# A change to a kernel

A Trainium2 kernel in raw Bass. Each change is traced through the code before it is run; then its result is given, and at the end why.

## The inputs

From the reference program:

~~~python
kernel_name = 'mk_gnn_resnorm_d4_gnn_r16_0a25a1'
~~~

The reference program's inputs, by name, type and shape:

~~~text
x: float32 [3125, 256]
src: int32 [53125]
dst: int32 [53125]
edge_type_3: int32 [53125]
edge_type_8: int32 [53125]
edge_weight: float32 [53125]
node_type_4: int32 [3125]
L0_gnn_W: float32 [256, 256]
L0_gnn_M: float32 [256, 256]
L1_gnn_W0: float32 [256, 256]
L1_gnn_al0: float32 [4, 64]
L1_gnn_ar0: float32 [4, 64]
L1_gnn_b0: float32 [256]
L1_gnn_W1: float32 [256, 256]
L1_gnn_al1: float32 [4, 64]
L1_gnn_ar1: float32 [4, 64]
L1_gnn_b1: float32 [256]
L2_gnn_W_Q: float32 [3, 4, 8, 32, 32]
L2_gnn_W_K: float32 [3, 4, 8, 32, 32]
L2_gnn_W_V: float32 [3, 4, 8, 32, 32]
L2_gnn_W_E: float32 [3, 3, 8, 32, 32]
L2_gnn_mu: float32 [3, 8, 3]
L2_gnn_Wo: float32 [3, 256, 256]
L2_gnn_bo: float32 [3, 256]
L2_gnn_ln1_g: float32 [3, 256]
L2_gnn_ln1_b: float32 [3, 256]
L2_gnn_ln2_g: float32 [3, 256]
L2_gnn_ln2_b: float32 [3, 256]
L2_gnn_w1: float32 [3, 256, 1024]
L2_gnn_b1: float32 [3, 1024]
L2_gnn_w2: float32 [3, 1024, 256]
L2_gnn_b2: float32 [3, 256]
L2_gnn_out_g: float32 [256]
L2_gnn_out_b: float32 [256]
L3_gnn_weight: float32 [8, 8192]
~~~

## The kernel

This version passes the check below. Parts that the changes do not touch are left out, as marked.

~~~python
from contextlib import ExitStack, contextmanager
import numpy as np
import concourse.bass as bass
from concourse import mybir
F32 = mybir.dt.float32
BF16 = mybir.dt.bfloat16
I32 = mybir.dt.int32
ALU = mybir.AluOpType
ACT = mybir.ActivationFunctionType
AX = mybir.AxisListType
P = 128
N = 3125
D = 256
E = 53125
T = -(-N // P)
NP = T * P
TAIL = N - (T - 1) * P
HD = 8
EP, EJ = 128, 416
RG, RP = 4, 104
SORT_J = 16
NSORT = EJ // SORT_J
EXTRA = EP * EJ - E
LASTCOL = EP - EXTRA
PAIRS = (E + 255 * T) // 256
PAIRS += -PAIRS % 8
CH = 2 * PAIRS
BODY = 8
NBODY = CH // BODY
HALF = NBODY // 2
WC = P // HD
# ... lines 32 to 44 stand in the diff
        self.idle = idle
        self.eng, self.sem, self.base, self.n, self.i, self.per = eng, sem, 0, 0, None, 0
    def do(self, ins):
        ins.then_inc(self.sem, 1)
        self.n += 1
        return self.n
    def wait(self, at=None):
        v = self.base + (self.n if at is None else at)
        self.eng.wait_ge(self.sem, v if self.i is None else self.i * self.per + v)
    def step(self, ins):
        self.do(ins)
        self.wait()
    def alone(self):
        self.eng.sem_inc(self.idle, 1)
# ... lines 59 to 67 left out
def build(nc, io):
    out = io["out"]
    rec = nc.dram_tensor("rec", ((CH + 1) * P, REC), F32, kind="Internal").ap()
    tab_y = nc.dram_tensor("tab_y", ((T + 1) * P, D), F32, kind="Internal").ap()
# ... lines 72 to 74 left out
    keep_i8 = nc.dram_tensor("keep_i8", (P, CH), I32, kind="Internal").ap()
    keep_w = nc.dram_tensor("keep_w", (P, CH), F32, kind="Internal").ap()
    lo_row = nc.dram_tensor("lo_row", (1, CH * P), BF16, kind="Internal").ap()
    tab_h = nc.dram_tensor("tab_h", (8 * NP, D), F32, kind="Internal").ap()
    outer = ExitStack()
    def keep(name, shape, dt=F32):
        return outer.enter_context(nc.sbuf_tensor(name, shape, dt))
    iota_row = keep("iota_row", [P, P])
    ident = keep("ident", [P, P])
# ... lines 84 to 86 left out
    X = keep("X", [P, T + 1, D])
    src_i = keep("src_i", [P, CH], I32)
    idx3_i = keep("idx3_i", [P, CH], I32)
    lo_s = keep("lo_s", [P, CH + 2 * BODY])
    tile_q = keep("tile_q", [1, PAIRS + 2], I32)
    H = keep("H", [P, T, D])
# ... lines 93 to 95 left out
    def stage():
        with nc.cleanup_on_exit():
            with ExitStack() as st:
                class S:
                    def sb(self, name, shape, dt=F32):
                        return st.enter_context(nc.sbuf_tensor(nc.make_name(name, True), shape, dt))
                    def ps(self, name, shape, dt=F32):
                        return st.enter_context(nc.psum_tensor(nc.make_name(name, True), shape, dt))
                    def sem(self, name):
                        return nc.alloc_semaphore(nc.make_name(name, True))
                yield S()
        nc.all_engine_barrier()
# ... lines 108 to 110 left out
            fn(i * 2 + 1, 1, i)
        if n % 2:
            fn(n - 1, 0, n // 2)
    def bc(ap, axis, n):
        v = ap.unsqueeze(axis)
        shape = list(v.shape)
# ... lines 117 to 123 stand in the diff
            @blk.gpsimd
            def _(e):
                nc.gpsimd.iota(io_i[:, :], pattern=[[1, P]], base=0, channel_multiplier=0).then_inc(s_i, 1)
                nc.gpsimd.iota(io_p[:, :], pattern=[[0, 1]], base=0, channel_multiplier=1).then_inc(s_i, 1)
                nc.gpsimd.memset(ident[:, :], 0.0).then_inc(s_z, 1)
                e.wait_ge(s_z, 1)
                nc.gpsimd.affine_select(out=ident[:, :], in_=ident[:, :], compare_op=ALU.not_equal, fill=1.0,
                                        base=0, pattern=[[-1, P]], channel_multiplier=1).then_inc(s_c, 1)
            @blk.vector
            def _(e):
# ... lines 134 to 153 stand in the diff
        R = skeep("R", [EP, EJ, REC])
        hi_c = skeep("hi_c", [EP, EJ])
        oh_hi = skeep("oh_hi", [EP, EJ, T], BF16)
        with stage() as s:
            rows_i = s.sb("rows_i", [RP, 4, RG * EP], I32)
            rows = s.sb("rows", [RP, 7, RG * EP])
# ... lines 160 to 170 stand in the diff
                        e.dma_start(to[0:RP - 1, (RG - 1) * EP:RG * EP],
                                    io[name][most:whole].rearrange("(p e) -> p e", p=RP - 1)).then_inc(s_in, 16)
# ... lines 173 to 181 stand in the diff
                @blk.vector
                def _(e):
                    L = Link(e, s_v)
                    nc.vector.memset(rows_i[:, :, (RG - 1) * EP:], -1).then_inc(s_fill, 1)
                    nc.vector.memset(rows[:, F_W, (RG - 1) * EP:], 0.0).then_inc(s_fill, 1)
                    nc.vector.memset(pad[:, :], 0.0).then_inc(s_p, 1)
                    e.wait_ge(s_p, 1)
                    nc.vector.memset(pad[:, :].rearrange("p (c f) -> p c f", f=REC)[:, :, F_LO:F_DST + 1], -1.0
                                     ).then_inc(s_p, 1)
                    L.do(nc.vector.memset(R[:, :, F_DST + 1:REC], 0.0))
                    e.wait_ge(s_in, 240)
                    L.do(nc.vector.tensor_copy(rows[:, F_SRC, :], rows_i[:, 0, :]))
                    L.do(nc.vector.tensor_copy(rows[:, F_DST, :], rows_i[:, 1, :]))
                    L.do(nc.vector.tensor_scalar(tmp_i[:, 0, :], rows_i[:, 1, :], 127, None, ALU.bitwise_and))
                    L.do(nc.vector.tensor_scalar(tmp_i[:, 1, :], rows_i[:, 1, :], 7, None, ALU.logical_shift_right))
                    L.wait()
# ... lines 198 to 202 left out
                    L.wait()
                    e.sem_inc(s_r, 1)
                    for f in range(7):
                        e.wait_ge(s_t, f + 1)
                        o = hi_c[:, :] if f == 6 else R[:, :, f]
                        L.do(nc.vector.tensor_copy(o, ptr[f][:, 0:EJ]))
                    L.wait()
# ... lines 210 to 212 left out
                def _(e):
                    e.wait_ge(s_r, 1)
                    for f in range(7):
                        for g in range(RG):
                            last = nc.tensor.transpose(ptr[f][:, g * RP:(g + 1) * RP],
                                                       rows[:, f, g * EP:(g + 1) * EP], ident[0:RP, 0:RP])
                        last.then_inc(s_t, 1)
# ... lines 220 to 228 left out
                def _(e):
                    e.sem_inc(s_m, 2)
                    def step(u, par, i):
                        e.wait_ge(s_m, u + 1)
                        nc.vector.tensor_tensor(oh[:, par, :, :], bc(iota_row[0:EP, :], 1, SORT_J),
                                                bc(R[:, bass.ds(u * SORT_J, SORT_J), F_LO], 2, P), ALU.is_equal
                                                ).then_inc(s_o, 1)
                    steps(e, NSORT, step)
                @blk.tensor
                def _(e):
                    def step(u, par, i):
                        e.wait_ge(s_o, u + 1)
                        e.wait_ge(s_e, u + 1)
                        for k in range(SORT_J):
                            last = nc.tensor.matmul(pc[par][:, k * T:(k + 1) * T], oh[:, par, k, :],
                                                    oh_hi[:, bass.ds(u * SORT_J + k, 1), :].rearrange("p a t -> p (a t)"),
                                                    start=True, stop=True)
                        last.then_inc(s_m, 1)
                    steps(e, NSORT, step)
                @blk.scalar
                def _(e):
                    e.sem_inc(s_e, 2)
                    def step(u, par, i):
                        e.wait_ge(s_m, u + 3)
                        nc.scalar.copy(cnt[:, :, bass.ds(u * SORT_J, SORT_J)],
                                       pc[par][:, 0:SORT_J * T].rearrange("p (j t) -> p t j", t=T)).then_inc(s_e, 1)
                    steps(e, NSORT, step)
        with stage() as s:
# ... lines 257 to 267 left out
            s_v, s_u, s_t, s_m = (s.sem(n) for n in ("v", "u", "t", "m"))
            with nc.Block() as blk:
                @blk.gpsimd
                def _(e):
                    nc.gpsimd.memset(upper[:, :], 1.0).then_inc(s_u, 1)
                    nc.gpsimd.memset(ones[:, :], 1.0).then_inc(s_u, 1)
                    nc.gpsimd.iota(q_i[:, :], pattern=[[1, PAIRS]], base=0, channel_multiplier=0).then_inc(s_u, 1)
                    e.wait_ge(s_u, 3)
                    nc.gpsimd.affine_select(out=upper[:, :], in_=upper[:, :], compare_op=ALU.is_gt, fill=0.0,
                                            base=0, pattern=[[1, P]], channel_multiplier=-1).then_inc(s_u, 1)
                @blk.tensor
                def _(e):
                    e.wait_ge(s_u, 4)
                    e.wait_ge(s_t, 1)
                    nc.tensor.matmul(pt[:, 0:T], upper[:, :], tot[:, :], start=True, stop=True)
                    nc.tensor.matmul(pt[:, T:2 * T], ones[:, :], tot[:, :], start=True, stop=True).then_inc(s_m, 1)
# ... lines 284 to 309 left out
        with stage() as s:
# ... lines 311 to 331 left out
            py = s.ps("py", [P, 512])
            pw = s.ps("pw", [P, 512])
            pty = s.ps("pty", [P, 512])
            s_tri, s_o, s_t, s_a, s_l, s_v, s_f, s_r, s_go, s_out = (
                s.sem(n) for n in ("tri", "o", "t", "a", "l", "v", "f", "r", "go", "out"))
            s_w, s_xt, s_xe, s_py, s_pw, s_ey, s_ew, s_ti, s_tz, s_tr, s_tt, s_ab = (
                s.sem(n) for n in ("w", "xt", "xe", "py", "pw", "ey", "ew", "ti", "tz", "tr", "tt", "ab"))
            s_d = [s.sem("d0"), s.sem("d1")]
            s_yo = [s.sem("yo0"), s.sem("yo1")]
            with nc.Block() as blk:
                @blk.sync
                def _(e):
                    def load(u):
                        if u >= 2:
                            e.wait_ge(s_f, u - 1)
                        n = SORT_J * EP if u < NSORT - 1 else SORT_J * EP - EXTRA
                        e.dma_start(drow[:, u % 2, :, :].rearrange("p j e -> p (j e)")[:, 0:n],
                                    io["dst"][u * SORT_J * EP:u * SORT_J * EP + n].unsqueeze(0)
                                    .to_broadcast([EP, n])).then_inc(s_d[u % 2], 16)
# ... lines 351 to 406 left out
                def _(e):
                    def rows(t):
# ... lines 409 to 433 left out
                def _(e):
# ... lines 435 to 437 left out
                    for u in range(NSORT):
# ... lines 439 to 450 left out
                        e.wait_ge(s_d[u % 2], u // 2 * 16 + 16)
# ... lines 452 to 454 left out
                        e.wait_ge(s_l, u + 1)
# ... lines 456 to 458 left out
                        e.sem_inc(s_f, 1)
# ... lines 460 to 462 left out
                        nc.vector.tensor_tensor(slot[:, j0:j0 + SORT_J], spos[:, :], same[:, :], ALU.add).then_inc(s_r, 1)
                    e.wait_ge(s_r, NSORT)
                @blk.gpsimd
                def _(e):
# ... lines 467 to 472 left out
                    nc.gpsimd.affine_select(out=beyond[:, :], in_=beyond[:, :], compare_op=ALU.is_gt, fill=float(CH * P),
                                            base=LASTCOL, pattern=[[0, 1]], channel_multiplier=-1).then_inc(s_tri, 1)
                    for u in range(NSORT):
                        e.wait_ge(s_r, u + 1)
                        e.sem_inc(s_go, 1)
                        for j in range(u * SORT_J, (u + 1) * SORT_J):
                            nc.gpsimd.indirect_dma_start(
                                out=rec, out_offset=bass.IndirectOffsetOnAxis(ap=slot[:, j:j + 1], axis=0),
                                in_=R[:, j, :], in_offset=None).then_inc(s_out, 16)
                    e.wait_ge(s_out, 16 * EJ)
    acc = keep("acc", [P, T, W8])
    pen = keep("pen", [P, NW, P + 1], BF16)
    link = keep("link", [P, NW, 2 * LH], BF16)
    mine = keep("mine", [P, HD // 2, 2])
# ... lines 487 to 591 stand in the diff
            skip_runtime_bounds_check_because="they come from a minimum with T - 1")
        return vals
    def order(text):
        return [(x[0], int(x[1:] or 0)) for x in text.split()]
    ORDER_V_DOTS = order("S0 W0 R0 t S1 A0 A1 W1 R1 S2 A2 A3 W2 R2 S3 A4 A5 W3 R3 A6 D1 A7 D2 D3")
# ... lines 597 to 599 left out
    def attend(Qs, heads, row, at_k, idx, table, scratch):
# ... lines 601 to 603 left out
        RW, LOB = 2, 3
        NQ, NPR = WC // 4, WC // 2
        with stage() as s:
# ... lines 607 to 619 left out
            gr = s.sb("gr", [1, HD])
            pq = [s.ps(f"pq{k}", [P, 4 * D]) for k in range(2)]
            pp = [s.ps(f"pp{k}", [P, 512]) for k in range(2)]
# ... lines 623 to 625 left out
            (s_go, s_oh, s_ev, s_q, s_mul, s_red, s_T1, s_G, s_Gm, s_eg, s_sub, s_exp, s_T4, s_T5, s_fac, s_ex, s_m, s_pp,
             s_acc, s_d, s_ma, s_ab, s_ac) = (s.sem(n) for n in (
                 "go", "oh", "ev", "q", "mul", "red", "T1", "G", "Gm", "eg", "sub", "exp", "T4", "T5", "fac", "ex", "m", "pp",
                 "acc", "d", "ma", "ab", "ac"))
            s_g = [[s.sem(f"g{b}{q}") for q in range(NQ)] for b in range(RW)]
            s_lo = [s.sem(f"lo{k}") for k in range(LOB)]
            with nc.Block() as blk:
                @blk.sync
                def _(e):
                    for k in range(2 * NW):
                        if k >= LOB:
                            e.wait_ge(s_q, 2 * (k - LOB + 1))
                        e.dma_start(oht[:, k % LOB, :], lo_row[:, k * NHALF:(k + 1) * NHALF].to_broadcast([P, NHALF])
                                    ).then_inc(s_lo[k % LOB], 16)
                @blk.gpsimd
                def _(e):
                    for w in range(NW):
                        for q in range(NQ):
                            if w >= RW:
                                e.wait_ge(s_pp, (w + 2 - RW) * NPR + (2 * q + 2))
                                e.sem_inc(s_go, 1)
                            for c in range(4 * q, 4 * q + 4):
                                nc.gpsimd.indirect_dma_start(
                                    out=ring[:, w % RW, c, :], out_offset=None, in_=table,
                                    in_offset=bass.IndirectOffsetOnAxis(ap=idx[:, w * WC + c:w * WC + c + 1], axis=0)
                                    ).then_inc(s_g[w % RW][q], 16)
# ... lines 652 to 724 left out
                def _(e):
# ... lines 726 to 732 left out
                    def rows(w, h):
# ... lines 734 to 757 left out
                def _(e):
# ... lines 759 to 768 left out
                    two = lambda a: a.rearrange("p (h c) -> p h c", h=2)
# ... lines 770 to 832 left out
                    def weigh(w, q):
# ... lines 834 to 837 left out
                        nc.vector.tensor_tensor(v, v, bc(ex, 3, D // heads), ALU.mult).then_inc(s_m, 1)
                    def add(w, tl, p):
                        if p == 0:
                            M.wait()
# ... lines 842 to 844 left out
                        nc.vector.tensor_tensor(a, a, pp[p % 2][:, 0:W8], ALU.add).then_inc(s_acc, 1)
# ... lines 846 to 866 left out
                    tl = tiles(NW - 1)
                    rescale(NW - 1, tl)
                    for q in range(NQ):
                        weigh(NW - 1, q)
                        if q:
                            add(NW - 1, tl, 2 * q - 2)
                            add(NW - 1, tl, 2 * q - 1)
                    add(NW - 1, tl, NPR - 2)
                    add(NW - 1, tl, NPR - 1)
# ... lines 876 to 888 stand in the diff
                    for b in range(RB):
                        fn(i * RB + b, b, i)
# ... lines 891 to 898 stand in the diff
                            e.wait_ge(s_p, p + 1)
                            e.sem_inc(s_go, 1)
                        for c in range(2):
                            nc.gpsimd.indirect_dma_start(
                                out=ring[:, b, k, c, :], out_offset=None, in_=table,
                                in_offset=bass.IndirectOffsetOnAxis(ap=idx[:, 2 * p + c:2 * p + c + 1], axis=0)
# ... lines 905 to 910 stand in the diff
                        for k in range(BP):
                            bank = pp[b % 2 * BP + k]
                            e.wait_ge(s_g[b][k], i * 32 + 32)
                            e.wait_ge(s_v, u * BP + (k + 1))
                            for c in range(2):
                                last = nc.tensor.matmul(bank[:, 0:D], oh[:, b, 2 * k + c, :],
                                                        ring[:, b, k, c, :], start=(c == 0), stop=(c == 1))
                            last.then_inc(s_p, 1)
# ... lines 919 to 924 stand in the diff
                                                        bias=lo_s[:, bass.ds(u * BODY + c, 1)])
                        last.then_inc(s_ab, 1)
                        e.wait_ge(s_p, u * BP + BP)
                        e.wait_ge(s_ab, u + 1)
                        if w_s is None:
                            nc.scalar.activation(oh[:, b, :, :], ab[:, b % 2, :, :], ACT.Relu, scale=-1.0, bias=1.0).then_inc(s_oh, 1)
                        else:
                            nc.scalar.activation(ab[:, b % 2, :, :], ab[:, b % 2, :, :], ACT.Relu, scale=-1.0, bias=1.0
                                                 ).then_inc(s_rl, 1)
                            e.wait_ge(s_rl, u + 1)
                            for c in range(BODY):
                                last = nc.scalar.activation(oh[:, b, c, :], ab[:, b % 2, c, :], ACT.Copy,
                                                            scale=w_s[:, bass.ds(u * BODY + c, 1)])
                            last.then_inc(s_oh, 1)
# ... lines 939 to 944 stand in the diff
                        for k in range(BP):
                            e.wait_ge(s_p, u * BP + (k + 1 + RB * BP))
                            e.wait_ge(s_v, u * BP + (k + 2 * BP))
                            a = acc[:, bass.ds(tl[k], 1), 0:D].rearrange("p a d -> p (a d)")
                            nc.vector.tensor_tensor(a, a, pp[b % 2 * BP + k][:, 0:D], ALU.add).then_inc(s_v, 1)
                    bodies(e, NBODY, step)
                    e.wait_ge(s_v, PAIRS + 2 * BP)
    KT = 5
    assert T % KT == 0 and NSORT == T + 1
    mv = keep("mv", [P, T, 2])
    WZ = D + 2 * HD
    def z_stage(first, name, b, Qs):
        src = X if first else H
        ok = lambda t: 0 <= t < T
        with stage() as s:
# ... lines 960 to 965 left out
            s_o = [s.sem(f"o{k}") for k in range(3)]
# ... lines 967 to 972 left out
                sb_ = s.sb("sb", [P, 4, D])
# ... lines 974 to 977 left out
            (s_w, s_ww, s_v, s_va, s_sq, s_rs, s_x, s_t, s_xe, s_m, s_z, s_er, s_bb, s_sb, s_y, s_z0, s_ez) = (s.sem(n) for n in (
                "w", "ww", "v", "va", "sq", "rs", "x", "t", "xe", "m", "z", "er", "bb", "sb", "y", "z0", "ez"))
            with nc.Block() as blk:
# ... lines 981 to 994 left out
                def _(e):
                    if not first:
                        e.wait_ge(s_bb, 16)
                    for t in range(T + 4):
                        if not first and ok(t):
                            if t >= 4:
                                e.wait_ge(s_y, t - 3)
                            nc.gpsimd.tensor_tensor(sb_[:, t % 4, :], X[:, t, :], bb[:, :], ALU.add).then_inc(s_sb, 1)
                        if ok(t - 4):
                            e.wait_ge(s_va if first else s_y, t - 3)
                            nc.gpsimd.memset(acc[:, t - 4, :], 0.0)
# ... lines 1006 to 1027 left out
                def _(e):
                    for u in range(-1, T + 4):
# ... lines 1030 to 1033 left out
                        if not first and ok(t):
                            e.wait_ge(s_y, t + 1)
# ... lines 1036 to 1039 left out
                        if ok(t):
                            e.wait_ge(s_t, t + 1)
                            if t >= 2:
                                e.wait_ge(s_m, t - 1)
                            nc.scalar.copy(xT[:, t % 2, :], px[t % 2][:, 0:D]).then_inc(s_xe, 1)
                        t = u - 3
                        if ok(t):
# ... lines 1047 to 1049 left out
                            nc.scalar.copy(zs[:, t % 3, :], po[t % 2][:, 0:W8]).then_inc(s_z, 1)
                            nc.scalar.copy(er[:, t, :], po[t % 2][:, W8:WZ]).then_inc(s_er, 1)
                @blk.vector
                def _(e):
                    L = Link(e, s_v)
                    if not first:
                        L.step(nc.vector.tensor_scalar(r[:, :, :], acc[:, 0:T, D:W8], 0.5, None, ALU.max))
                        L.step(nc.vector.reciprocal(r[:, :, :], r[:, :, :]))
# ... lines 1058 to 1065 stand in the diff
                            if ok(t):
                                e.wait_ge(s_sq, t + 1)
                                nc.vector.reciprocal(rs[:, t:t + 1], rs[:, t:t + 1]).then_inc(s_rs, 1)
                                e.wait_ge(s_rs, t + 1)
                                e.wait_ge(s_va, t + 1)
                                nc.vector.tensor_scalar(X[:, t, :], X[:, t, :], mv[:, t, 0:1], rs[:, t:t + 1],
                                                        ALU.subtract, ALU.mult).then_inc(s_x, 1)
                        else:
                            t = u + 1
                            if ok(t):
                                e.wait_ge(s_sb, t + 1)
                                L.do(nc.vector.tensor_tensor(Y[:, t % 3, :].rearrange("p (h x) -> p h x", h=4),
                                                             acc[:, t, 0:D].rearrange("p (h x) -> p h x", h=4),
                                                             bc(r[:, t, 0:4], 2, D // 4), ALU.mult))
# ... lines 1080 to 1082 left out
                            if ok(t) or ok(u):
                                L.wait()
                            if ok(t):
                                nc.vector.tensor_tensor(Y[:, t % 3, :], Y[:, t % 3, :], sb_[:, t % 4, :], ALU.add).then_inc(s_y, 1)
                            if ok(u):
                                nc.vector.scalar_tensor_tensor(H[:, u, :], Z[:, u % 3, :], -1.0, Y[:, u % 3, :], ALU.add, ALU.add
                                                               ).then_inc(s_x, 1)
                        if u == 1:
                            e.wait_ge(s_w, 48)
# ... lines 1092 to 1096 left out
                            e.sem_inc(s_ww, 1)
# ... lines 1098 to 1115 left out
    def dense_stage(l, nxt, Qs=None):
        front, end = l is not None, nxt is None
        with stage() as s:
# ... lines 1119 to 1121 left out
            s_v, s_xm, s_f, s_xt, s_gm, s_kv, s_q, s_h, s_z = (s.sem(n) for n in (
                "v", "xm", "f", "xt", "gm", "kv", "q", "h", "z"))
            s_sq = s.sem("sq")
            if front:
# ... lines 1126 to 1129 left out
                rows = s.sb("rows", [P, 8, D])
# ... lines 1131 to 1145 left out
            else:
# ... lines 1147 to 1149 left out
                sb_ = s.sb("sb", [P, 4, D])
# ... lines 1151 to 1153 left out
                s_x, s_kx, s_bb, s_sb, s_y, s_z0, s_ez, s_va = (s.sem(n) for n in ("x", "kx", "bb", "sb", "y", "z0", "ez", "va"))
            if not end:
# ... lines 1156 to 1165 left out
                s_wp, s_wq, s_mu, s_t, s_e2, s_m2, s_wt = (s.sem(n) for n in ("wp", "wq", "mu", "t", "e2", "m2", "wt"))
                s_o = [s.sem("o0"), s.sem("o1")]
                pt, po = tail[0], tail[1:4]
            else:
# ... lines 1170 to 1173 left out
                s_kx, s_w3, s_x, s_x3, s_y, s_fx, s_xx, s_g3, s_cd, s_ca = (
# ... lines 1175 to 1187 left out
            with nc.Block() as blk:
# ... lines 1189 to 1517 left out
                def _(e):
                    L = Link(e, s_v)
                    def N(t):
# ... lines 1521 to 1662 left out
    def gnn3():
        with ExitStack() as es:
            idx8_i = es.enter_context(nc.sbuf_tensor("idx8_i", [P, CH], I32))
            w_s = es.enter_context(nc.sbuf_tensor("w_s", [P, CH + 2 * BODY], F32))
            with stage() as s:
                s_l = s.sem("l")
                with nc.Block() as blk:
                    @blk.vector
                    def _(e):
                        nc.vector.memset(w_s[:, CH:], 0.0)
                    @blk.sync
                    def _(e):
                        e.dma_start(idx8_i[:, :], keep_i8).then_inc(s_l, 16)
                        e.dma_start(w_s[:, 0:CH], keep_w).then_inc(s_l, 16)
                        e.wait_ge(s_l, 32)
            sum_edges(idx8_i, tab_h, w_s)
        with stage() as s:
            st = s.sb("st", [P, T, 6])
            rs = s.sb("rs", [P, T])
            s_v, s_a, s_va, s_sq, s_x, s_o = (s.sem(n) for n in ("v", "a", "va", "sq", "x", "o"))
            NG = T // KT
            with nc.Block() as blk:
                @blk.sync
                def _(e):
                    for g in range(NG):
                        e.wait_ge(s_x, KT * g + KT)
                        if g < NG - 1:
                            e.dma_start(out[g * KT * P:(g + 1) * KT * P, :].rearrange("(t p) d -> p t d", p=P),
                                        X[:, g * KT:(g + 1) * KT, :]).then_inc(s_o, 16)
                        else:
                            e.dma_start(out[g * KT * P:(T - 1) * P, :].rearrange("(t p) d -> p t d", p=P),
                                        X[:, g * KT:T - 1, :]).then_inc(s_o, 16)
                            e.dma_start(out[(T - 1) * P:N, :], X[0:TAIL, T - 1, :]).then_inc(s_o, 16)
                    e.wait_ge(s_o, 16 * (NG + 1))
                @blk.scalar
                def _(e):
                    for g in range(NG):
                        e.wait_ge(s_va, KT * g + KT)
                        nc.scalar.activation(rs[:, g * KT:(g + 1) * KT], mv[:, g * KT:(g + 1) * KT, 1], ACT.Sqrt, bias=eps_c[:, :]
                                             ).then_inc(s_sq, 1)
                @blk.vector
                def _(e):
                    L = Link(e, s_v)
                    def sums(g):
                        ts = slice(g * KT, (g + 1) * KT)
                        nc.vector.tensor_tensor(X[:, ts, :], X[:, ts, :], acc[:, ts, 0:D], ALU.add).then_inc(s_a, 1)
                    def measure(g):
# ... lines 1710 to 1712 left out
                        L.wait()
                        for t in range(g * KT, (g + 1) * KT):
                            nc.vector.bn_aggr(mv[:, t, :], st[:, t, :]).then_inc(s_va, 1)
                    def apply(g):
# ... lines 1717 to 1719 left out
                        for t in range(g * KT, (g + 1) * KT):
                            nc.vector.tensor_scalar(X[:, t, :], X[:, t, :], mv[:, t, 0:1], rs[:, t:t + 1],
                                                    ALU.subtract, ALU.mult).then_inc(s_x, 1)
                    sums(0)
                    sums(1)
                    for g in range(NG):
                        measure(g)
                        if g + 2 < NG:
                            sums(g + 2)
# ... lines 1729 to 1735 stand in the diff
    outer.close()
_INS = ["x", "src", "dst", "edge_type_3", "edge_type_8", "edge_weight", "node_type_4", "L0_gnn_W", "L0_gnn_M",
        "L1_gnn_W0", "L1_gnn_al0", "L1_gnn_ar0", "L1_gnn_b0", "L1_gnn_W1", "L1_gnn_al1", "L1_gnn_ar1", "L1_gnn_b1",
        "L2_gnn_W_Q", "L2_gnn_W_K", "L2_gnn_W_V", "L2_gnn_W_E", "L2_gnn_mu", "L2_gnn_Wo", "L2_gnn_bo",
        "L2_gnn_ln1_g", "L2_gnn_ln1_b", "L2_gnn_ln2_g", "L2_gnn_ln2_b", "L2_gnn_w1", "L2_gnn_b1", "L2_gnn_w2",
        "L2_gnn_b2", "L2_gnn_out_g", "L2_gnn_out_b", "L3_gnn_weight"]
def kernel(**inputs):
# ... lines 1743 to 1745 left out
    arrays, io = {}, {}
    for name in _INS:
        a = np.ascontiguousarray(inputs[name])
        arrays[f"in_{name}"] = a
        io[name] = nc.dram_tensor(f"in_{name}", a.shape, mybir.dt.from_np(a.dtype), kind="ExternalInput").ap()
    io["out"] = nc.dram_tensor("out_0", (N, D), F32, kind="ExternalOutput").ap()
# ... lines 1752 to 1754 left out
~~~

## The check

Each version is built for the chip and then run in the instruction-level simulator with its race detector on. The run must end, and the outputs must be finite and agree with the reference within bounds. A version can fail by a data race, a semaphore race, a deadlock, NaN or inf, wrong values, a read of memory that it has not written, or a refusal by the build. The simulator fills memory that was never written with NaN and refuses most reads of bytes that still belong to an earlier tile. The race detector takes semaphore waits and drains, with what follows from them, as order. Queue order serves between TensorE's matmuls and transposes, except in the row-tile case below; on another engine it does not order a compute instruction's write after an earlier compute instruction's read, whatever the distance. It also counts as data races, when nothing orders them, two engines on one PSUM bank and 32-partition quadrant, reads included; two matmuls from different row tiles of one tiling mode into one bank and quadrant; and two Pool instructions in which different Q7 cores both read or both write the same 16 partitions, the cores being counted from each operand's start partition. A wait on an engine's compute instruction covers its earlier compute instructions. Most reads of SBUF or PSUM bytes last written under another tensor's name are refused, padding included.

## Change 1, to the kernel above

~~~diff
--- before.py
+++ after.py
@@ -32,13 +32,14 @@
 NW = CH // WC
 REC = 8
 F_SRC, F_I3, F_I8, F_W, F_LO, F_DST = range(6)
-LG, LP = 4, CH // 4
+LG = 4
+LN = [min(P, CH - g * P) for g in range(LG)]
 BIG = 1e30
 EPS = 1e-5
 W8 = D + HD
 LH = 2 * WC + 2
 NHALF = WC // 2 * P
-assert CH % WC == 0 and NW % 2 == 1 and NBODY % 2 == 0 and CH % LG == 0 and 0 < EXTRA < EP and NSORT % 2 == 0 and CH <= 512
+assert CH % WC == 0 and NW % 2 == 1 and NBODY % 2 == 0 and 0 < LN[-1] and 0 < EXTRA < EP and NSORT % 2 == 0 and CH <= 512
 assert EJ == RG * RP and EJ % SORT_J == 0
 class Link:
     def __init__(self, eng, sem, idle=None):
@@ -117,7 +118,7 @@
         shape[axis] = n
         return v.to_broadcast(shape)
     with stage() as s:
-        s_x, s_c, s_z, s_i = s.sem("x"), s.sem("c"), s.sem("z"), s.sem("i")
+        s_c, s_z, s_i = s.sem("c"), s.sem("z"), s.sem("i")
         io_i = s.sb("io_i", [P, P], I32)
         io_p = s.sb("io_p", [P, 1], I32)
         with nc.Block() as blk:
@@ -134,20 +135,12 @@
                 nc.vector.memset(eps_c[:, :], EPS)
                 nc.vector.memset(tile_q[:, PAIRS:], 0)
                 nc.vector.memset(lo_s[:, CH:], -1.0)
-                nc.vector.memset(X[:, T - 1:, :], 0.0).then_inc(s_x, 1)
+                nc.vector.memset(X[:, T - 1:, :], 0.0)
                 e.wait_ge(s_i, 2)
                 nc.vector.tensor_copy(part_c[:, :], io_p[:, :])
                 nc.vector.tensor_copy(iota_row[:, :], io_i[:, :])
                 e.wait_ge(s_c, 1)
                 nc.vector.tensor_copy(ident_b[:, :], ident[:, :])
-            @blk.sync
-            def _(e):
-                s_d = s.sem("d")
-                e.dma_start(X[:, 0:T - 1, :], io["x"][0:(T - 1) * P, :].rearrange("(t p) d -> p t d", p=P)
-                            ).then_inc(s_d, 16)
-                e.wait_ge(s_x, 1)
-                e.dma_start(X[0:TAIL, T - 1, :], io["x"][(T - 1) * P:N, :]).then_inc(s_d, 16)
-                e.wait_ge(s_d, 32)
     with ExitStack() as sorting:
         def skeep(name, shape, dt=F32):
             return sorting.enter_context(nc.sbuf_tensor(name, shape, dt))
@@ -160,11 +153,26 @@
             tmp_i = s.sb("tmp_i", [RP, 2, RG * EP], I32)
             pad = s.sb("pad", [P, CH * REC])
             ptr = [s.ps(f"ptr{k}", [EP, 512]) for k in range(7)]
-            s_in, s_p, s_r, s_v, s_t, s_pad, s_fill = (s.sem(n) for n in ("in", "p", "r", "v", "t", "pad", "fill"))
+            s_in, s_p, s_r, s_v, s_t, s_pad, s_fill, s_d = (s.sem(n) for n in ("in", "p", "r", "v", "t", "pad", "fill", "d"))
+            most, whole = (RG - 1) * RP * EP, (EJ - 1) * EP
             with nc.Block() as blk:
+                @blk.scalar
+                def _(e):
+                    e.wait_ge(s_fill, 2)
+                    for to, name in ((rows_i[:, 2, :], "edge_type_3"), (rows_i[:, 3, :], "edge_type_8"), (rows[:, F_W, :], "edge_weight")):
+                        e.dma_start(to[:, 0:(RG - 1) * EP].rearrange("p (g e) -> p g e", g=RG - 1),
+                                    io[name][0:most].rearrange("(g p e) -> p g e", g=RG - 1, p=RP)).then_inc(s_in, 16)
+                        e.dma_start(to[0:RP - 1, (RG - 1) * EP:RG * EP],
+                                    io[name][most:whole].rearrange("(p e) -> p e", p=RP - 1)).then_inc(s_in, 16)
+                        e.dma_start(to[RP - 1:RP, (RG - 1) * EP:(RG - 1) * EP + LASTCOL],
+                                    io[name][whole:E].unsqueeze(0)).then_inc(s_in, 16)
+                    e.wait_ge(s_in, 240)
+                    e.dma_start(X[:, 0:T - 1, :], io["x"][0:(T - 1) * P, :].rearrange("(t p) d -> p t d", p=P)
+                                ).then_inc(s_d, 16)
+                    e.dma_start(X[0:TAIL, T - 1, :], io["x"][(T - 1) * P:N, :]).then_inc(s_d, 16)
+                    e.wait_ge(s_d, 32)
                 @blk.sync
                 def _(e):
-                    most, whole = (RG - 1) * RP * EP, (EJ - 1) * EP
                     def load(to, name):
                         e.dma_start(to[:, 0:(RG - 1) * EP].rearrange("p (g e) -> p g e", g=RG - 1),
                                     io[name][0:most].rearrange("(g p e) -> p g e", g=RG - 1, p=RP)).then_inc(s_in, 16)
@@ -173,9 +181,8 @@
                         e.dma_start(to[RP - 1:RP, (RG - 1) * EP:(RG - 1) * EP + LASTCOL],
                                     io[name][whole:E].unsqueeze(0)).then_inc(s_in, 16)
                     e.wait_ge(s_fill, 2)
-                    for k, name in enumerate(("src", "dst", "edge_type_3", "edge_type_8")):
-                        load(rows_i[:, k, :], name)
-                    load(rows[:, F_W, :], "edge_weight")
+                    load(rows_i[:, 0, :], "src")
+                    load(rows_i[:, 1, :], "dst")
                     e.wait_ge(s_p, 2)
                     e.dma_start(rec[0:CH * P, :].rearrange("(p c) f -> p (c f)", p=P), pad[:, :]).then_inc(s_pad, 16)
                     e.wait_ge(s_pad, 16)
@@ -487,105 +494,6 @@
     one_r = keep("one_r", [1, P])
     neg_r = keep("neg_r", [1, HD])
     one_c = keep("one_c", [P, 1])
-    with stage() as s:
-        rt = s.sb("rt", [LP, LG, P * REC])
-        dstc = s.sb("dstc", [P, CH])
-        idx8_c = s.sb("idx8_c", [P, CH], I32)
-        w_c = s.sb("w_c", [P, CH])
-        dsth = s.sb("dsth", [P, NW, HD, WC])
-        grp = s.sb("grp", [P, NW, P])
-        lastd = s.sb("lastd", [1, CH])
-        conn = s.sb("conn", [1, CH])
-        single = s.sb("single", [1, CH])
-        row_l = s.sb("row_l", [1, NW, 2, LH], BF16)
-        ones_r = s.sb("ones_r", [1, P], BF16)
-        lo_b = s.sb("lo_b", [LP, LG, P], BF16)
-        ptr = [s.ps(f"ptr{k}", [P, 512]) for k in range(8)]
-        s_in, s_t, s_v, s_x, s_g, s_y, s_r, s_l, s_b, s_lo = (s.sem(n) for n in ("in", "t", "v", "x", "g", "y", "r", "l", "b", "lo"))
-        banks = -(-NW // 4)
-        LW = 7
-        parts = -(-NW // LW)
-        with nc.Block() as blk:
-            @blk.sync
-            def _(e):
-                e.dma_start(rt[:, :, :], rec[0:CH * P, :].rearrange("(g p e) f -> p g (e f)", g=LG, p=LP)).then_inc(s_in, 16)
-                e.wait_ge(s_lo, 1)
-                e.dma_start(lo_row.rearrange("o (g p e) -> p (o g) e", g=LG, p=LP), lo_b[:, :, :]).then_inc(s_r, 16)
-                e.wait_ge(s_y, 1)
-                e.dma_start(keep_i8, idx8_c[:, :]).then_inc(s_r, 16)
-                e.dma_start(keep_w, w_c[:, :]).then_inc(s_r, 16)
-                e.dma_start(lastd[:, :], dstc[P - 1:P, :]).then_inc(s_r, 16)
-                e.wait_ge(s_r, 64)
-            @blk.scalar
-            def _(e):
-                e.wait_ge(s_in, 16)
-                nc.scalar.copy(lo_b[:, :, :], rt[:, :, :].rearrange("p g (e f) -> p g e f", f=REC)[:, :, :, F_LO]).then_inc(s_lo, 1)
-            @blk.tensor
-            def _(e):
-                e.wait_ge(s_in, 16)
-                for f in range(6):
-                    for g in range(LG):
-                        last = nc.tensor.transpose(ptr[f][:, g * LP:(g + 1) * LP],
-                                                   rt[:, g, :].rearrange("p (e f) -> p f e", f=REC)[:, f, :],
-                                                   ident[0:LP, 0:LP])
-                    last.then_inc(s_t, 1)
-                e.wait_ge(s_x, 1)
-                for w in range(NW):
-                    last = nc.tensor.transpose(ptr[w // 4][:, (w % 4) * P:(w % 4 + 1) * P],
-                                               dsth[:, w, :, :].rearrange("p h c -> p (h c)"), ident[:, :])
-                    if w % 4 == 3 or w == NW - 1:
-                        last.then_inc(s_g, 1)
-                e.wait_ge(s_l, 1)
-                for k in range(parts):
-                    n = min(LW, NW - LW * k)
-                    nc.tensor.matmul(ptr[k][:, 0:n * 2 * LH], ones_r[:, :],
-                                     row_l[:, LW * k:LW * k + n, :, :].rearrange("o w h e -> o (w h e)"), start=True, stop=True
-                                     ).then_inc(s_b, 1)
-            @blk.gpsimd
-            def _(e):
-                nc.gpsimd.memset(acc[:, :, :], 0.0)
-            @blk.vector
-            def _(e):
-                L = Link(e, s_v)
-                L.do(nc.vector.memset(pen[:, :, :], 0.0))
-                L.do(nc.vector.memset(row_l[:, :, :, :], -BIG))
-                L.do(nc.vector.memset(ones_r[:, :], 1.0))
-                L.do(nc.vector.memset(one_r[:, :], 1.0))
-                L.do(nc.vector.memset(neg_r[:, :], -1.0))
-                L.do(nc.vector.memset(one_c[:, :], 1.0))
-                L.step(nc.vector.memset(mine[:, :, :], 0.0))
-                for k in range(HD // 2):
-                    L.do(nc.vector.memset(mine[32 * k:32 * k + 1, k, :], 1.0))
-                L.do(nc.vector.memset(conn[:, :], 1.0))
-                for f, o in enumerate((src_i, idx3_i, idx8_c, w_c, lo_s, dstc)):
-                    e.wait_ge(s_t, f + 1)
-                    L.do(nc.vector.tensor_copy(o[:, 0:CH], ptr[f][:, 0:CH]))
-                L.wait()
-                e.sem_inc(s_y, 1)
-                L.step(nc.vector.tensor_copy(dsth[:, :, :, :], bc(dstc[:, :].rearrange("p (w c) -> p w c", c=WC), 2, HD)))
-                e.sem_inc(s_x, 1)
-                for k in range(banks):
-                    n = min(4, NW - 4 * k)
-                    e.wait_ge(s_g, k + 1)
-                    L.do(nc.vector.tensor_copy(grp[:, 4 * k:4 * k + n, :].rearrange("p w e -> p (w e)"), ptr[k][:, 0:n * P]))
-                L.wait()
-                L.step(nc.vector.tensor_tensor(pen[:, :, 1:P], grp[:, :, 0:P - 1], grp[:, :, 1:P], ALU.not_equal))
-                L.do(nc.vector.tensor_scalar(pen[:, :, 1:P], pen[:, :, 1:P], -BIG, None, ALU.mult))
-                e.wait_ge(s_r, 64)
-                L.do(nc.vector.tensor_tensor(conn[:, 1:CH], lastd[:, 0:CH - 1], dstc[0:1, 1:CH], ALU.not_equal))
-                L.do(nc.vector.tensor_tensor(single[:, :], lastd[:, :], dstc[0:1, :], ALU.not_equal))
-                L.wait()
-                for k in range(2):
-                    at = row_l[:, :, k, 1:LH - 1].rearrange("o w (c two) -> o w c two", two=2)
-                    for n, v in ((0, conn), (1, single)):
-                        L.do(nc.vector.tensor_scalar(at[:, :, :, n], v[:, :].rearrange("o (w c) -> o w c", c=WC), -BIG, None, ALU.mult))
-                L.wait()
-                e.sem_inc(s_l, 1)
-                for k in range(parts):
-                    n = min(LW, NW - LW * k)
-                    e.wait_ge(s_b, k + 1)
-                    L.do(nc.vector.tensor_copy(link[:, LW * k:LW * k + n, :].rearrange("p w e -> p (w e)"), ptr[k][:, 0:n * 2 * LH]))
-                L.wait()
     def tiles_of(e_type, u):
         _, vals = nc.values_load_multi_w_load_instructions(
             tile_q[0:1, bass.ds(u * (BODY // 2), BODY // 2)], engines=[e_type], min_val=0, max_val=T - 1,
@@ -876,13 +784,32 @@
                     e.wait_ge(s_acc, NW * NPR + 2)
     RB = 4
     BP = BODY // 2
-    def sum_edges(idx, table, w_s=None):
+    def sum_edges(idx, table, w_s=None, sort=False):
         with stage() as s:
             ring = s.sb("ring", [P, RB, BP, 2, D])
             oh = s.sb("oh", [P, RB, BODY, P])
             ab = s.sb("ab", [P, 2, BODY, P], BF16)
             pp = [s.ps(f"pp{k}", [P, 512]) for k in range(2 * BP)]
             s_oh, s_p, s_v, s_ab, s_rl, s_go = (s.sem(n) for n in ("oh", "p", "v", "ab", "rl", "go"))
+            if sort:
+                rt = s.sb("rt", [P, LG, P * REC])
+                dstc = s.sb("dstc", [P, CH])
+                idx8_c = s.sb("idx8_c", [P, CH], I32)
+                w_c = s.sb("w_c", [P, CH])
+                dsth = s.sb("dsth", [P, NW, HD, WC])
+                change = s.sb("change", [P, P])
+                lastd = s.sb("lastd", [1, CH])
+                conn = s.sb("conn", [1, CH])
+                single = s.sb("single", [1, CH])
+                row_l = s.sb("row_l", [1, NW, 2, LH], BF16)
+                ones_r = s.sb("ones_r", [1, P], BF16)
+                lo_b = s.sb("lo_b", [P, LG, P], BF16)
+                s_in, s_t, s_w, s_x, s_gr, s_y, s_r, s_l, s_b, s_lo, s_src, s_los, s_h = (s.sem(n) for n in (
+                    "in", "t", "w", "x", "gr", "y", "r", "l", "b", "lo", "src", "los", "h"))
+                banks = -(-NW // 4)
+                LW = 7
+                parts = -(-NW // LW)
+                cut = (LG - 1) * P
             s_g = [[s.sem(f"g{b}{k}") for k in range(BP)] for b in range(RB)]
             def bodies(e, n, fn):
                 with e.Fori(0, n // RB) as i:
@@ -891,8 +818,27 @@
                 for u in range(n - n % RB, n):
                     fn(u, u % RB, u // RB)
             with nc.Block() as blk:
+                if sort:
+                    @blk.sync
+                    def _(e):
+                        e.dma_start(rt[:, 0:LG - 1, :], rec[0:cut * P, :].rearrange("(g p e) f -> p g (e f)", g=LG - 1, p=P)
+                                    ).then_inc(s_in, 16)
+                        e.dma_start(rt[0:LN[-1], LG - 1, :], rec[cut * P:CH * P, :].rearrange("(p e) f -> p (e f)", e=P)
+                                    ).then_inc(s_in, 16)
+                        e.wait_ge(s_lo, 1)
+                        e.dma_start(lo_row[:, 0:cut * P].rearrange("o (g p e) -> p (o g) e", g=LG - 1, p=P), lo_b[:, 0:LG - 1, :]
+                                    ).then_inc(s_r, 16)
+                        e.dma_start(lo_row[:, cut * P:CH * P].rearrange("o (p e) -> (o p) e", e=P), lo_b[0:LN[-1], LG - 1, :]
+                                    ).then_inc(s_r, 16)
+                        e.wait_ge(s_y, 1)
+                        e.dma_start(lastd[:, :], dstc[P - 1:P, :]).then_inc(s_r, 16)
+                        e.dma_start(keep_i8, idx8_c[:, :]).then_inc(s_r, 16)
+                        e.dma_start(keep_w, w_c[:, :]).then_inc(s_r, 16)
+                        e.wait_ge(s_r, 80)
                 @blk.gpsimd
                 def _(e):
+                    if sort:
+                        e.wait_ge(s_src, 1)
                     for p in range(PAIRS):
                         b, k = p // BP % RB, p % BP
                         if p >= RB * BP:
@@ -905,6 +851,26 @@
                                 ).then_inc(s_g[b][k], 16)
                 @blk.tensor
                 def _(e):
+                    if sort:
+                        e.wait_ge(s_in, 32)
+                        for k, f in enumerate((F_SRC, F_LO, F_I3, F_I8, F_W, F_DST)):
+                            for g, n in enumerate(LN):
+                                last = nc.tensor.transpose(pp[k][:, g * P:g * P + n],
+                                                           rt[0:n, g, :].rearrange("p (e f) -> p f e", f=REC)[:, f, :],
+                                                           ident[0:n, 0:n])
+                            last.then_inc(s_t, 1)
+                        e.wait_ge(s_x, 1)
+                        for w in range(NW):
+                            last = nc.tensor.matmul(pp[w // 4][:, (w % 4) * P:(w % 4 + 1) * P],
+                                                    dsth[:, w, :, :].rearrange("p h c -> p (h c)"), change[:, :], start=True, stop=True)
+                            if w % 4 == 3 or w == NW - 1:
+                                last.then_inc(s_gr, 1)
+                        e.wait_ge(s_l, 1)
+                        for k in range(parts):
+                            n = min(LW, NW - LW * k)
+                            nc.tensor.matmul(pp[k][:, 0:n * 2 * LH], ones_r[:, :],
+                                             row_l[:, LW * k:LW * k + n, :, :].rearrange("o w h e -> o (w h e)"), start=True, stop=True
+                                             ).then_inc(s_b, 1)
                     e.sem_inc(s_p, RB * BP)
                     def step(u, b, i):
                         e.wait_ge(s_oh, u + 1)
@@ -919,6 +885,13 @@
                     bodies(e, NBODY, step)
                 @blk.scalar
                 def _(e):
+                    if sort:
+                        nc.scalar.copy(acc[:, :, 0:D], H[:, :, :]).then_inc(s_h, 1)
+                        e.wait_ge(s_in, 32)
+                        col = rt[:, :, :].rearrange("p g (e f) -> p g e f", f=REC)[:, :, :, F_LO]
+                        nc.scalar.copy(lo_b[:, 0:LG - 1, :], col[:, 0:LG - 1, :])
+                        nc.scalar.copy(lo_b[0:LN[-1], LG - 1, :], col[0:LN[-1], LG - 1, :]).then_inc(s_lo, 1)
+                        e.wait_ge(s_los, 1)
                     def step(u, b, i):
                         for c in range(BODY):
                             last = nc.scalar.activation(ab[:, b % 2, c, :], iota_row[:, :], ACT.Abs, scale=-1.0,
@@ -939,6 +912,54 @@
                     bodies(e, NBODY, step)
                 @blk.vector
                 def _(e):
+                    if sort:
+                        L = Link(e, s_w)
+                        L.do(nc.vector.memset(pen[:, :, :], 0.0))
+                        L.do(nc.vector.memset(row_l[:, :, :, :], -BIG))
+                        L.do(nc.vector.memset(ones_r[:, :], 1.0))
+                        L.do(nc.vector.memset(one_r[:, :], 1.0))
+                        L.do(nc.vector.memset(neg_r[:, :], -1.0))
+                        L.do(nc.vector.memset(one_c[:, :], 1.0))
+                        L.step(nc.vector.memset(mine[:, :, :], 0.0))
+                        for k in range(HD // 2):
+                            L.do(nc.vector.memset(mine[32 * k:32 * k + 1, k, :], 1.0))
+                        L.do(nc.vector.memset(conn[:, :], 1.0))
+                        L.do(nc.vector.tensor_copy(change[:, 0:1], ident[:, 0:1]))
+                        L.do(nc.vector.tensor_tensor(change[:, 1:P], ident[:, 1:P], ident[:, 0:P - 1], ALU.subtract))
+                        e.wait_ge(s_t, 1)
+                        nc.vector.tensor_copy(src_i[:, 0:CH], pp[0][:, 0:CH]).then_inc(s_src, 1)
+                        e.wait_ge(s_t, 2)
+                        nc.vector.tensor_copy(lo_s[:, 0:CH], pp[1][:, 0:CH]).then_inc(s_los, 1)
+                        for k, o in ((2, idx3_i), (3, idx8_c), (4, w_c), (5, dstc)):
+                            e.wait_ge(s_t, k + 1)
+                            L.do(nc.vector.tensor_copy(o[:, 0:CH], pp[k][:, 0:CH]))
+                        e.wait_ge(s_src, 1)
+                        e.wait_ge(s_los, 1)
+                        L.wait()
+                        e.sem_inc(s_y, 1)
+                        L.step(nc.vector.tensor_copy(dsth[:, :, :, :], bc(dstc[:, :].rearrange("p (w c) -> p w c", c=WC), 2, HD)))
+                        e.sem_inc(s_x, 1)
+                        for k in range(banks):
+                            n = min(4, NW - 4 * k)
+                            e.wait_ge(s_gr, k + 1)
+                            v = pp[k][:, 0:n * P].rearrange("p (w e) -> p w e", e=P)
+                            L.do(nc.vector.tensor_scalar(pen[:, 4 * k:4 * k + n, 1:P], v[:, :, 1:P], 0.0, -BIG, ALU.not_equal, ALU.mult))
+                        e.wait_ge(s_r, 48)
+                        L.do(nc.vector.tensor_tensor(conn[:, 1:CH], lastd[:, 0:CH - 1], dstc[0:1, 1:CH], ALU.not_equal))
+                        L.do(nc.vector.tensor_tensor(single[:, :], lastd[:, :], dstc[0:1, :], ALU.not_equal))
+                        L.wait()
+                        for k in range(2):
+                            at = row_l[:, :, k, 1:LH - 1].rearrange("o w (c two) -> o w c two", two=2)
+                            for n, v in ((0, conn), (1, single)):
+                                L.do(nc.vector.tensor_scalar(at[:, :, :, n], v[:, :].rearrange("o (w c) -> o w c", c=WC), -BIG, None, ALU.mult))
+                        L.wait()
+                        e.sem_inc(s_l, 1)
+                        for k in range(parts):
+                            n = min(LW, NW - LW * k)
+                            e.wait_ge(s_b, k + 1)
+                            L.do(nc.vector.tensor_copy(link[:, LW * k:LW * k + n, :].rearrange("p w e -> p (w e)"), pp[k][:, 0:n * 2 * LH]))
+                        L.wait()
+                        e.wait_ge(s_h, 1)
                     e.sem_inc(s_v, 2 * BP)
                     def step(u, b, i):
                         tl = tiles_of(mybir.EngineType.DVE, u)
@@ -1058,8 +1079,7 @@
                     for u in range(-1, T + 2):
                         if first:
                             if ok(u):
-                                L.step(nc.vector.tensor_tensor(H[:, u, :], H[:, u, :], acc[:, u, 0:D], ALU.add))
-                                L.step(nc.vector.scalar_tensor_tensor(X[:, u, :], H[:, u, :], 0.0, X[:, u, :], ALU.max, ALU.add))
+                                L.step(nc.vector.scalar_tensor_tensor(X[:, u, :], acc[:, u, 0:D], 0.0, X[:, u, :], ALU.max, ALU.add))
                                 L.step(nc.vector.bn_stats(st[:, u % 2, :], X[:, u, :]))
                                 nc.vector.bn_aggr(mv[:, u, :], st[:, u % 2, :]).then_inc(s_va, 1)
                             t = u - 1
@@ -1729,7 +1749,7 @@
                         if g:
                             apply(g - 1)
                     apply(NG - 1)
-    sum_edges(src_i, tab_y)
+    sum_edges(src_i, tab_y, sort=True)
     gnn1()
     gnn2()
     gnn3()
~~~

### Trace

1. The diff, hunk by hunk.
 - Constants: `LP` goes and `LN` arrives. CH=464, so LN=[128,128,128,80]. NW=29, WC=16, LH=34.
 - First stage: `s_x` and the X loads go; the memset of `X[:, T - 1:, :]` stays.
 - Rows stage: a scalar block loads three of five inputs on `s_in`, then X on the new `s_d`; sync keeps src and dst.
 - The sorting stage after `one_c` is removed, with its `acc` memset.
 - `sum_edges` gets `sort=True`: buffers `rt`, `dstc`, `idx8_c`, `w_c`, `dsth`, `change`, `lastd`, `conn`, `single`, `row_l`, `ones_r`, `lo_b`, 13 semaphores, banks `pp[0..7]`, and preludes on all five engines.
 - `z_stage`: the sum of H and acc goes; X now reads `acc` directly.
 - The call becomes `sum_edges(src_i, tab_y, sort=True)`.

2. Constants. 464 - 3*128 = 80, so `0 < LN[-1]` holds. `cut` = 384. `rec[0:cut * P]` has 49152 = 3*128*128 rows, and the rest has 10240 = 80*128. Chunk g*128+p lands in rt[p, g], and its transpose lands in column g*128+p. The last column is 463, inside one 512-word bank.

3. X moved. Does the tail DMA still follow the memset? The memset runs in the first stage, which ends with `nc.all_engine_barrier()`, and the DMA is in a later stage. The two X DMAs write disjoint planes, and `e.wait_ge(s_d, 32)` holds the scalar queue until both land. The removed `s_x` had one wait, also removed.

4. `s_in` in the rows stage. Sync issues 2*3 DMAs for 96 and scalar issues 3*3 for 144, together 240. Vector and scalar both wait for 240, the full total, so no subset can meet it. Both queues wait `s_fill` at 2 before writing over the memset tails, and their rows are disjoint. The tuple has eight names for eight semaphores.

5. Space in the sort stage. Ring 32768, oh 16384 and ab 4096 make 53248. The sort buffers are rt 16384, six rows of 1856, dsth 14848, change 512, row_l 3944, ones_r 256 and lo_b 1024: 48104. The visible kept tensors come to roughly 99000 (X 26624, H 25600, acc 26400, pen 7482, link 3944 and small ones). That is about 200 KB against the about 208 KiB that the Trainium skill's SBUF page gives as usable. The kept lines left out cannot be added exactly, but the margin is about 12 KB. The eight `pp` tiles fill PSUM, and the sort adds none.

6. Unwritten bytes. Does anything read `rt[80:128, 3, :]`? Transposes read `rt[0:n, g, :]`, with n=80 for g=3. Scalar copies `col[:, 0:LG - 1, :]` and `col[0:LN[-1], LG - 1, :]`. The DMA reads `lo_b[0:LN[-1], LG - 1, :]`. Nothing touches the hole. Merging "(o g)" now meets a size-1 dim whose stride does not fit; the existing `acc[:, bass.ds(tl[k], 1), 0:D].rearrange("p a d -> p (a d)")` merges a size-1 dim with stride 264 over 256, so that merge is accepted.

7. Prelude PSUM. Transpose order SRC, LO, I3, I8, W, DST fills pp[0..5]. Vector copies each bank after `s_t` k+1 while TensorE is on another bank. TensorE returns to pp[0] only after `s_x`, which follows `L.wait()` plus waits on `s_src` and `s_los`, so all six reads are done. The 29 products use banks 0 to 7, and `s_gr` rises at w=3,7,...,27 and 28, eight times for eight waits. Row product k is at most 7*68=476 columns, and `s_l` follows an `L.wait()` that covers the pen reads. Main matmuls wait on `s_v`, whose `sem_inc(s_v, 2 * BP)` follows the last `L.wait()`.

8. Values of the product. Column j of `change` is ident column j minus column j-1, so the output is dst[j,c] - dst[j-1,c], zero exactly when they agree. The integers are at most 3124 or -1. `not_equal` 0 then times -BIG matches the removed pair of operations. `change` is written under `L.do` and waited for before `s_x`.

9. acc. Scalar copies H into `acc[:, :, 0:D]`, `s_h` is waited by vector before any add, and Pool's later `memset(acc[:, t - 4, :], 0.0)` covers columns D to W8 before the attention reads them. X becomes max(H+sum,0)+X, as before. Whether left-out lines read the old summed H cannot be seen.

10. `s_r` on sync. The increments, in issue order, are lo_row first part, lo_row second part, then after `s_y`: `lastd` from `dstc[P - 1:P, :]`, `keep_i8`, `keep_w`. Each adds 16, for 80 in all. Sync's own end wait is 80. Vector, however, has `e.wait_ge(s_r, 48)` before reading `lastd[:, 0:CH - 1]`. Does 48 mean that lastd has landed?

11. Testing step 10. After `s_y` sync issues lastd, keep_i8 and keep_w back to back; no wait separates them. No wait on 32 separates them from the lo_row stores either. Sums of 48 include lo_row twice plus lastd, but also lo_row twice plus keep_i8, or one lo_row plus keep_i8 and keep_w. Partial engine increments mix too. The Trainium skill's DMA page states that completion is not FIFO per issuing engine, and that two DMAs in flight on one semaphore can fill a count before the earlier one has landed. The removed code waited for 64 out of 64, which no subset could meet; 48 out of 80 can be met by other sets.

12. Could another line order lastd before vector's read? Vector's earlier waits are `s_t`, `s_src`, `s_los`, its own `s_w`, and `s_gr`, none raised by sync. The wait on 80 is sync's alone, at the end of its block. So `conn` and `single` can read `lastd` before its DMA has written it, and nothing closes the gap.

13. Remaining places. Pool's first gathers wait `s_src`; scalar's lo_s reads wait `s_los`. `keep_i8` and `keep_w` are complete by sync's 80 and read stages later. `s_in` at 32 is the full total of its two loads.

14. Weighing. Everything except `s_r` closes. The wait on 48 can be met by different increments of five DMAs in flight, which is a semaphore race on every schedule because the two stores are issued freely behind lastd. The unordered read of `lastd` is the same fault seen as a data race, but the wait itself is the ambiguous thing and is met first. Forecast: failure as a semaphore race at `e.wait_ge(s_r, 48)`.

Verdict before the run: it fails with a semaphore race (chance of passing: 8 in 100).

### Result

The version failed with a semaphore race.

~~~text
SemaphoreRace: DVE (I-7417) waits for semaphore $112 r_4976 >= 48, which can be met by SP (I-5005) (incremented it to 16), SP (I-5006) (incremented it to 32), SP (I-5008) (incremented it to 48) and also by SP (I-5008) (incremented it to 48), SP (I-5009) (incremented it to 64), SP (I-5010) (incremented it to 80): on hardware the wait may pass after either.
~~~

## Trying a fix

Step 11 found it: I-5005 and I-5006 are the lo_row stores, I-5008 the lastd load, I-5009 and I-5010 the keep stores; DVE's 48 on r_4976 fits both sets. The lastd load needs a semaphore no other DMA raises; its place before the keep stores stays.

~~~diff
--- before.py
+++ after.py
@@ -805,6 +805,6 @@
                 ones_r = s.sb("ones_r", [1, P], BF16)
                 lo_b = s.sb("lo_b", [P, LG, P], BF16)
-                s_in, s_t, s_w, s_x, s_gr, s_y, s_r, s_l, s_b, s_lo, s_src, s_los, s_h = (s.sem(n) for n in (
-                    "in", "t", "w", "x", "gr", "y", "r", "l", "b", "lo", "src", "los", "h"))
+                s_in, s_t, s_w, s_x, s_gr, s_y, s_r, s_l, s_b, s_lo, s_src, s_los, s_h, s_ld = (s.sem(n) for n in (
+                    "in", "t", "w", "x", "gr", "y", "r", "l", "b", "lo", "src", "los", "h", "ld"))
                 banks = -(-NW // 4)
                 LW = 7
@@ -832,8 +832,8 @@
                                     ).then_inc(s_r, 16)
                         e.wait_ge(s_y, 1)
-                        e.dma_start(lastd[:, :], dstc[P - 1:P, :]).then_inc(s_r, 16)
+                        e.dma_start(lastd[:, :], dstc[P - 1:P, :]).then_inc(s_ld, 16)
                         e.dma_start(keep_i8, idx8_c[:, :]).then_inc(s_r, 16)
                         e.dma_start(keep_w, w_c[:, :]).then_inc(s_r, 16)
-                        e.wait_ge(s_r, 80)
+                        e.wait_ge(s_r, 64)
                 @blk.gpsimd
                 def _(e):
@@ -945,5 +945,5 @@
                             v = pp[k][:, 0:n * P].rearrange("p (w e) -> p w e", e=P)
                             L.do(nc.vector.tensor_scalar(pen[:, 4 * k:4 * k + n, 1:P], v[:, :, 1:P], 0.0, -BIG, ALU.not_equal, ALU.mult))
-                        e.wait_ge(s_r, 48)
+                        e.wait_ge(s_ld, 16)
                         L.do(nc.vector.tensor_tensor(conn[:, 1:CH], lastd[:, 0:CH - 1], dstc[0:1, 1:CH], ALU.not_equal))
                         L.do(nc.vector.tensor_tensor(single[:, :], lastd[:, :], dstc[0:1, :], ALU.not_equal))
~~~

Only the lastd load raises s_ld, so 16 is its full total and orders both reads of lastd. The other four DMAs sum to 64 on s_r, which sync waits for in full; vector's wait holds the block open for lastd. The patch adds one semaphore and no memory. The remaining risk is a later fault that the stopped run hid, such as a left-out reader of the old H, which makes a pass likely but not sure. Chance of passing: 86 in 100.

The patched version passed the check.

The run confirms that with `lastd` on `s_ld` the program ends with no race and outputs within bounds; the patched version was not run on a chip. The patch cures the fault: vector's 16 is the full total of one DMA. It takes back no part of the change. Which store or load each SP number is follows from issue order, as the message names none.

## Why change 1 failed

By itself, a count of part of the total on a semaphore shared by DMAs in flight names none of them. A wait for part of the total is sure only if each increment that it does not count is ordered after the wait or after the increments that it counts; here the keep stores are ordered after neither. The rule is the message's, and the Trainium skill's DMA page agrees: completion is not FIFO per issuing engine. Before the change, vector waited for 64 of 64 ahead of the same read.

A chip could be harmed: the same page reports stale partitions on trn2 from a shared semaphore. Here `conn` and `single` could be computed from bytes of `lastd` that have not landed (not run).

The trace in hindsight. Steps 10 to 12 hold and decided it. Recounted and right: 96 + 144 = 240 on `s_in`, eight `s_gr` increments for eight waits, 7*68 = 476 columns, and 48104 bytes of sort buffers. Step 11 listed other mixtures than the message's second set, but by the same rule. The second fault of step 14, the unordered read of `lastd`, is the same gap; the patched version lacks it. Its pass also settles the doubts over space (step 5) and summed H (step 9), in the check only; both rested partly on left-out lines.

To carry over. When a change adds or splits DMAs on one semaphore, compare every wait with all the increments that the semaphore can get. An increment that the wait does not count must be ordered after the wait or after the increments that it counts. Where it is ordered after neither, give the DMA that the reader needs its own semaphore, add that order, or wait for the full total.
